# Gated compressed, selected and windowed attention followed by a top-two expert network

A Trainium2 kernel in raw Bass, and a series of changes to it. Each change is traced through the code, then its result is given.

Each trip over the batch normalises an image of 1024 tokens, forms a compressed, a block-selected and a windowed attention branch, mixes them through gates, and adds a feed-forward layer of eight experts weighted by a top-two router. The tensor queue fills eight PSUM banks in the order of `psum_plan`, and the scalar and vector queues empty them, while Pool gathers windows and blocks and does part of the windowed softmax. Every bank has a `bank_full` and a `bank_read` semaphore whose counts come from `filled`, `free_for` and `copied`. Many dependences inside the vector queue go through `link`, which increments `dve_done` and waits for it, 70 times a trip. In the expert loop the two slots of `xe` carry the scaled input from the vector queue to the tensor queue.

## The inputs

The reference program's inputs, by name, type and shape:

~~~text
x: float32 [4, 128, 32, 32]
L0_conv_qkv_cmp_w: float32 [128, 384]
L0_conv_qkv_cmp_b: float32 [384]
L0_conv_qkv_slc_w: float32 [128, 384]
L0_conv_qkv_slc_b: float32 [384]
L0_conv_cmpk_w1: float32 [2048, 256]
L0_conv_cmpk_b1: float32 [256]
L0_conv_cmpk_w2: float32 [256, 128]
L0_conv_cmpk_b2: float32 [128]
L0_conv_cmpv_w1: float32 [2048, 256]
L0_conv_cmpv_b1: float32 [256]
L0_conv_cmpv_w2: float32 [256, 128]
L0_conv_cmpv_b2: float32 [128]
L0_conv_pos_embed: float32 [1, 16, 128]
L0_conv_win_qkv_w: float32 [128, 384]
L0_conv_win_qkv_b: float32 [384]
L0_conv_win_proj_w: float32 [128, 128]
L0_conv_win_proj_b: float32 [128]
L0_conv_win_bias_table: float32 [169, 4]
L0_conv_proj_cmp_w: float32 [128, 128]
L0_conv_proj_cmp_b: float32 [128]
L0_conv_proj_slc_w: float32 [128, 128]
L0_conv_proj_slc_b: float32 [128]
L0_conv_gate_w1: float32 [128, 32]
L0_conv_gate_b1: float32 [32]
L0_conv_gate_w2: float32 [32, 3]
L0_conv_gate_b2: float32 [3]
L0_ffn_Wr: float32 [128, 8]
L0_ffn_br: float32 [8]
L0_ffn_ln_g: float32 [8, 128]
L0_ffn_ln_b: float32 [8, 128]
L0_ffn_W1: float32 [8, 128, 512]
L0_ffn_b1: float32 [8, 512]
L0_ffn_W2: float32 [8, 512, 128]
L0_ffn_b2: float32 [8, 128]
~~~

## The kernel

This version passes the check below. Parts that the changes do not touch are left out, as marked.

~~~python
import concourse.bass as bass
from concourse import mybir
from contextlib import ExitStack
F32 = mybir.dt.float32
U32 = mybir.dt.uint32
ALU = mybir.AluOpType
ACT = mybir.ActivationFunctionType
AX = mybir.AxisListType
B, C, H, W = 4, 128, 32, 32
N = H * W
NT = N // 128
HEADS, HD = 4, 32
SCALE = HD ** -0.5
KS = 4
NPOS = KS * KS
NBH = (H - KS) // 2 + 1
NB = NBH * NBH
M0, M1 = 128, NB - 128
NSEL = 16
NBLK = (H // KS) * (W // KS)
WS = 7
GRID = 5
WTOK = WS * WS
GH = C // 4
WIN_DMAS = 16 * (2 + 2 * WTOK)
NWIN = GRID * GRID
NPAIR = (NWIN + 1) // 2
NGRP = (NPAIR + 1) // 2
E, HF = 8, 512
HC = HF // 128
EPS_C, EPS_T = 1e-6, 1e-5
O_LAG = 6
PW_LAG, OW_LAG = 2, 3
SEL_STEP = NGRP - 1
WPARTS = [(0, 10), (10, 10), (20, 5)]
COLS = ["bq_c", "bk_c", "bv_c", "bq_s", "bk_s", "bv_s", "bq_w", "bk_w", "b1k0", "b1k1", "b1v0", "b1v1",
        "b2k", "gate_b1", "gate_b2", "br", "m0", "m1"]
COL = {n: i for i, n in enumerate(COLS)}
COL_B1 = len(COLS)
COL_G = COL_B1 + E * HC
COL_LB = COL_G + E
COL_POS = COL_LB + E
NCOL = COL_POS + NPOS
ROW_BVW, ROW_B2V, ROW_PROJ, ROW_IOTA = 0, 128, 256, 640
NROW = 648
def psum_plan():
    plan, uses, at = {}, [0] * 8, [0]
    def fill(*names, pair=False):
        if pair and at[0] % 2:
            at[0] += 1
        for name in names:
            bank = at[0] % 8
            plan[name] = (bank, uses[bank])
            uses[bank] += 1
            at[0] += 1
# ... lines 56 to 59 left out
    for s in "cs":
        for t in range(NT + 1):
            if t < NT:
                fill(f"S{s}{t}a", f"S{s}{t}b", pair=True)
            if t >= 1:
                fill(f"T{s}{t - 1}a", f"T{s}{t - 1}b")
# ... lines 66 to 92 left out
def pairs_of(g):
    return [p for p in (2 * g, 2 * g + 1) if p < NPAIR]
def pair_rows(p):
    return 64 * (len(windows_of(p)) - 1) + WTOK
def group_shape(g):
    return HEADS * len(pairs_of(g)), pair_rows(2 * g)
def windows_of(p):
    return [w for w in (2 * p, 2 * p + 1) if w < NWIN]
def build(nc, x, wqkv_c, wqkv_s, wqkv_w, w1k, w1v, w2k, w2v, gate_w1, gate_w2, projs, wr, fw1, fw2, fb2,
          bias_tab, cols_d, rows_d, ident_d, out):
    plan, uses = psum_plan()
    DVE_LINKS = 70
    with ExitStack() as ctx:
        def sb(name, shape, dt=F32):
            return ctx.enter_context(nc.sbuf_tensor(name, shape, dt))
        def sem(name):
            return ctx.enter_context(nc.semaphore(name))
# ... lines 110 to 128 left out
        def col(name, p0=0, p1=128):
            return cols[p0:p1, COL[name]:COL[name] + 1]
# ... lines 131 to 160 left out
        R = sb("R", [128, 2 * HEADS * N])
        PT = R[:, :].rearrange("p (a h n) -> p a h n", a=2, h=HEADS)
        at = [0]
        def part(n):
            at[0] += n
            return R[:, at[0] - n:at[0]]
# ... lines 167 to 191 left out
        Z = sb("Z", [128, 2, HEADS])
# ... lines 193 to 210 left out
        ps = ctx.enter_context(nc.psum_tensor("ps", [128, 8 * 512], F32))
# ... lines 212 to 230 left out
        def bank(name):
            k = plan[name][0]
            return ps[:, 512 * k:512 * k + 512]
        def free_for(b, name):
            k, n = plan[name]
            return bank_read[k], b * uses[k] + n
        def filled(b, name):
            k, n = plan[name]
            return bank_full[k], b * uses[k] + n + 1
        def copied(b, name):
            k, n = plan[name]
            return bank_read[k], b * uses[k] + n + 1
        def full_sem(name):
            return bank_full[plan[name][0]]
        def read_sem(name):
            return bank_read[plan[name][0]]
        def window(w):
            r, c = divmod(w, GRID)
            return WS * r, min(WS, H - WS * r), WS * c, min(WS, W - WS * c)
# ... lines 250 to 287 left out
        def _(pool):
# ... lines 289 to 292 left out
            gp.memset(gw2_sb[:, :], 0.0).then_inc(zeroed, 1)
            gp.memset(wbias[:, :, :], 0.0).then_inc(zeroed, 1)
            pool.wait_ge(zeroed, 5)
            pool.dma_start(gw1_sb[:, 0:GH], gate_w1).then_inc(win_in, 16)
            pool.dma_start(gw2_sb[0:GH, :], gate_w2).then_inc(win_in, 16)
            side = 2 * WS - 1
            for j in range(2):
                for rq in range(WS):
                    for cq in range(WS):
                        p = 64 * j + WS * rq + cq
                        r0, c0 = WS - 1 - rq, WS - 1 - cq
                        pool.dma_start(wbias[p:p + 1, :, :].rearrange("p h (a c) -> p h a c", a=WS),
                                       bias_tab[:, r0:r0 + WS, c0:c0 + WS].unsqueeze(0)).then_inc(win_in, 16)
            gp.memset(kbdw[:, :, :], 0.0).then_inc(zeroed, 1)
            gp.memset(kbd[:, :, :], 0.0).then_inc(zeroed, 1)
            with pool.Fori(0, B) as b:
                def inverse_root(k):
                    pool.wait_ge(var_ready, b * 3 + k + 1)
                    gp.tensor_tensor(rstd[:, :], vpe[:, :], minus_half[:, :], ALU.pow).then_inc(rstd_ready, 1)
                inverse_root(0)
                pool.wait_ge(*copied(b, "xh0"))
                pool.wait_ge(*copied(b, "xh1"))
                pool.nop(nofuse=True)
                for wr in range(GRID):
                    nr = min(WS, H - WS * wr)
                    for wc, nw in ((0, GRID - 1), (GRID - 1, 1)):
                        ncol = WS if wc == 0 else W - WS * wc
                        last = gp.tensor_copy(
                            xwin[:, GRID * wr + wc:GRID * wr + wc + nw, :].rearrange("p w (r c) -> p w r c", r=WS)[:, :, 0:nr, 0:ncol],
                            xhatT[:, WS * wr:WS * wr + nr, WS * wc:WS * wc + nw * ncol].rearrange("p r (w c) -> p w r c", w=nw))
                last.then_inc(xwin_ready, 1)
                for br in range(H // KS):
                    last = gp.tensor_copy(
                        xblk[:, 8 * br:8 * br + 8, :].rearrange("p k (r c) -> p k r c", r=KS),
                        xhatT[:, KS * br:KS * br + KS, :].rearrange("p r (k c) -> p k r c", c=KS))
                last.then_inc(xblk_ready, 1)
                def select_tokens():
                    pool.wait_ge(xblk_ready, b + 1)
                    pool.wait_ge(sel_ready, b + 1)
                    pool.nop(nofuse=True)
                    for i in range(NSEL):
                        idx = pool.value_load(topc[0:1, i:i + 1], min_val=0, max_val=NBLK - 1)
                        last = gp.tensor_copy(xg[:, i, :], xblk[:, bass.ds(idx, 1), :].rearrange("p a s -> p (a s)"))
                    last.then_inc(xg_ready, 1)
                for g in range(NGRP + 1):
                    if g < NGRP:
                        n, np_ = group_shape(g)
                        pool.wait_ge(wmax_ready, b * NGRP + g + 1)
                        v = tw[0:np_, g % 3, 0:n * WTOK].rearrange("p (a m) -> p a m", m=WTOK)
                        gp.tensor_tensor(v, v, nmw[0:np_, g % 3, 0:n].unsqueeze(2).to_broadcast([np_, n, WTOK]),
                                         ALU.add).then_inc(wsub_ready, 1)
                    if g >= 1:
                        n, np_ = group_shape(g - 1)
                        k = (g - 1) % 3
                        pool.wait_ge(wrz_ready, b * NGRP + g)
                        v = ew[0:np_, k, 0:n * WTOK].rearrange("p (a m) -> p a m", m=WTOK)
                        gp.tensor_tensor(v, v, rZw[0:np_, k, 0:n].unsqueeze(2).to_broadcast([np_, n, WTOK]),
                                         ALU.mult).then_inc(wprob_ready, 1)
                    if g == 3:
                        select_tokens()
                inverse_root(1)
                inverse_root(2)
# ... lines 355 to 399 left out
                def exps(s, base, t, m):
                    act.wait_ge(max_ready, b * 2 * NT + base + t + 1)
                    for h in range(HEADS):
                        name = f"S{s}{t}{'ab'[h // 2]}"
                        last = sc.activation(Pb[:, t % 2, h, 0:m], bank(name)[:, (h % 2) * m:(h % 2) * m + m], ACT.Exp,
                                             bias=nmx[:, t % 2, h:h + 1], accum_out=Z[:, t % 2, h:h + 1])
                        if h % 2:
                            last.then_inc(read_sem(name), 1)
                def second_chunk(s, t, m1):
                    name = f"T{s}{t}b"
                    act.wait_ge(*filled(b, name))
                    dst = PT[0:m1, 1, :, 128 * t:128 * t + 128]
                    src = bank(name)[0:m1, :].rearrange("p (h n) -> p h n", h=HEADS)
                    if s == "c":
                        sc.activation(dst, src, ACT.Copy, accum_out=impacc[0:m1, 1, t:t + 1]).then_inc(read_sem(name), 1)
                    else:
                        sc.activation(dst, src, ACT.Copy).then_inc(read_sem(name), 1)
# ... lines 417 to 463 left out
                          .then_inc(read_sem(f"h{i}_{c}"), 1)
                for i in range(2):
                    act.wait_ge(*filled(b, f"out{i}"))
                    sc.activation(xo[:, 512 * i:512 * i + 512], bank(f"out{i}"), ACT.Copy)\
                      .then_inc(read_sem(f"out{i}"), 1)
                act.wait_ge(*copied(b, "out0"))
                act.wait_ge(*copied(b, "out1"))
                act.dma_start(out[bass.ds(b, 1), :, :].rearrange("a p n -> (a p) n"), xo).then_inc(out_done, 16)
        @block.vector
        def _(dve):
            ve = nc.vector
            ve.memset(ps[:, :], 0.0).then_inc(psum_zeroed, 1)
            with dve.Fori(0, B) as b:
                links = [0]
                def link(ins):
                    links[0] += 1
                    ins.then_inc(dve_done, 1)
                    dve.wait_ge(dve_done, b * DVE_LINKS + links[0])
                def normalise(k, src, dst, eps, ready):
                    for t in range(NT):
                        last = ve.bn_stats(stats[:, t, :], src[:, t, :])
                    link(last)
                    dve.nop(nofuse=True)
                    for t in range(NT):
                        last = ve.bn_aggr(mv[:, t, :], stats[:, t, :])
                    link(last)
                    ve.tensor_scalar(vpe[:, :], mv[:, :, 1], eps, None, ALU.add).then_inc(var_ready, 1)
                    dve.wait_ge(rstd_ready, b * 3 + k + 1)
                    for t in range(NT):
                        last = ve.tensor_scalar(dst[:, t, :], src[:, t, :], mv[:, t, 0:1], rstd[:, t:t + 1],
                                                ALU.subtract, ALU.mult)
                        if t % 4 == 3:
                            last.then_inc(ready, 1)
                dve.wait_ge(const_in, 48)
                dve.wait_ge(*copied(b, "xt0"))
                dve.wait_ge(*copied(b, "xt1"))
                normalise(0, x_tok, xhat_tok, EPS_C, xhat_tok_ready)
                dve.wait_ge(*copied(b, "kc0"))
                dve.wait_ge(*copied(b, "kc1"))
                for s in range(NPOS):
                    r, c = divmod(s, KS)
                    ve.tensor_scalar(kp[:, s, :].rearrange("p (r c) -> p r c", r=NBH),
                                     kcT[:, r:r + 2 * NBH - 1:2, c:c + 2 * NBH - 1:2],
                                     cols[:, COL_POS + s:COL_POS + s + 1], None, ALU.add).then_inc(kp_ready, 1)
                for i in range(2):
# ... lines 509 to 511 left out
                def queries(name, bias):
                    for i in range(2):
                        dve.wait_ge(*filled(b, f"{name}{i}"))
                        ve.tensor_scalar(qT[:, 512 * i:512 * i + 512], bank(f"{name}{i}"), col(bias), SCALE,
                                         ALU.add, ALU.mult).then_inc(read_sem(f"{name}{i}"), 1)
# ... lines 517 to 537 left out
                def maxima(s, t, m):
                    dve.wait_ge(*filled(b, f"S{s}{t}a"))
                    dve.wait_ge(*filled(b, f"S{s}{t}b"))
                    k = plan[f"S{s}{t}a"][0]
                    v = ps[:, 512 * k:512 * k + 1024].rearrange("p (a n) -> p a n", a=2)[:, :, 0:2 * m]
                    ve.tensor_reduce(nmx[:, t % 2, :].rearrange("p (a h) -> p a h", a=2),
                                     v.rearrange("p a (h m) -> p a h m", h=2), AX.X, ALU.max, negate=True)\
                      .then_inc(max_ready, 1)
                def divide(s, t, m):
                    dve.wait_ge(*copied(b, f"S{s}{t}b"))
                    link(ve.reciprocal(rZ[:, t % 2, :], Z[:, t % 2, :]))
                    for h in range(HEADS):
                        last = ve.tensor_scalar(Pb[:, t % 2, h, 0:m], Pb[:, t % 2, h, 0:m], rZ[:, t % 2, h:h + 1],
                                                None, ALU.mult)
                    last.then_inc(prob_ready, 1)
                def first_chunk(s, t):
                    name = f"T{s}{t}a"
                    dve.wait_ge(*filled(b, name))
                    dst = PT[:, 0, :, 128 * t:128 * t + 128]
                    src = bank(name).rearrange("p (h n) -> p h n", h=HEADS)
                    if s == "c":
                        ve.tensor_scalar(dst, src, 1.0, None, ALU.mult, ALU.add,
                                         accum_out=impacc[:, 0, t:t + 1]).then_inc(read_sem(name), 1)
                    else:
                        ve.tensor_copy(dst, src).then_inc(read_sem(name), 1)
                def branch_output(s, i, dst):
                    dve.wait_ge(*filled(b, f"O{s}{i}"))
                    ve.tensor_copy(dst[:, 512 * i:512 * i + 512], bank(f"O{s}{i}")).then_inc(read_sem(f"O{s}{i}"), 1)
                def tiles(s, m, dst):
                    for t in range(NT + 2):
                        if t < NT:
                            maxima(s, t, m)
                        if t >= 2:
                            first_chunk(s, t - 2)
                        if 1 <= t <= NT:
                            divide(s, t - 1, m)
                        if t == O_LAG + 1:
                            branch_output(s, 0, dst)
                tiles("c", NB, ocT)
                dve.wait_ge(*copied(b, f"Tc{NT - 1}a"))
                dve.wait_ge(*copied(b, f"Tc{NT - 1}b"))
                ve.tensor_reduce(impcol[:, 0:1], impacc[:, 0, :], AX.X, ALU.add)
                ve.tensor_reduce(impcol[0:M1, 1:2], impacc[0:M1, 1, :], AX.X, ALU.add).then_inc(impcol_ready, 1)
                queries("qs", "bq_s")
                branch_output("c", 1, ocT)
                def top_blocks():
                    dve.wait_ge(*filled(b, "imp"))
                    ve.tensor_copy(imprun[0:1, 0, :], bank("imp")[0:1, 0:NB]).then_inc(read_sem("imp"), 1)
                    dve.wait_ge(*copied(b, "imp"))
                    dve.nop(nofuse=True)
                    link(ve.max(top[0:1, 0:8], imprun[0:1, 0, :]))
                    dve.nop(nofuse=True)
                    ve.max_index(topi[0:1, 0:8], top[0:1, 0:8], imprun[0:1, 0, :])
                    link(ve.match_replace(imprun[0:1, 1, :], top[0:1, 0:8], imprun[0:1, 0, :], -1.0))
                    dve.nop(nofuse=True)
                    link(ve.max(top[0:1, 8:16], imprun[0:1, 1, :]))
                    dve.nop(nofuse=True)
                    link(ve.max_index(topi[0:1, 8:16], top[0:1, 8:16], imprun[0:1, 1, :]))
                    ve.tensor_scalar(topc[0:1, :], topi[0:1, :], float(NBLK - 1), None, ALU.min).then_inc(sel_ready, 1)
                def flip(name, bias):
                    dve.wait_ge(*filled(b, name))
                    ve.tensor_scalar(kdup[:, :, :, :],
                                     bank(name)[:, 0:NSEL * NPOS].rearrange("p (k s) -> p k s", s=NPOS)
                                     .unsqueeze(2).to_broadcast([128, NSEL, 2, NPOS]),
                                     col(bias), None, ALU.add).then_inc(read_sem(name), 1)
                    dve.wait_ge(*copied(b, name))
                    link(ve.transpose(kflip[:, :, :, :].rearrange("p k a s -> p (k a s)"),
                                      kdup[:, :, :, :].rearrange("p k a s -> p (k a s)")))
                    link(ve.tensor_scalar(khalf[:, :, :], kflip[:, :, 0, :], col("m0"), None, ALU.mult))
                def selected_keys():
                    flip("ks", "bk_s")
                    for h in range(HEADS):
                        p0, p1 = HD * h, HD * h + HD
                        last = ve.scalar_tensor_tensor(
                            out=kbd[p0:p1, h, :].rearrange("p (k i) -> p k i", i=NPOS), in0=kflip[p0:p1, :, 1, :],
                            scalar=col("m1", p0, p1), in1=khalf[p0:p1, :, :], op0=ALU.mult, op1=ALU.add)
                    last.then_inc(kbd_sel_ready, 1)
                    dve.wait_ge(kbd_sel_ready, b + 1)
                def selected_values():
                    flip("vs", "bv_s")
                    ve.scalar_tensor_tensor(
                        out=vselT[:, :].rearrange("p (k i) -> p k i", i=NPOS), in0=kflip[:, :, 1, :],
                        scalar=col("m1"), in1=khalf[:, :, :], op0=ALU.mult, op1=ALU.add).then_inc(vselT_ready, 1)
                dve.wait_ge(win_in, WIN_DMAS)
                for g in range(NGRP + OW_LAG):
                    if g < NGRP:
# ... lines 624 to 639 left out
                        ve.tensor_reduce(nmw[0:np_, k, 0:n], tw[0:np_, k, 0:m].rearrange("p (a m) -> p a m", m=WTOK),
                                         AX.X, ALU.max, negate=True).then_inc(wmax_ready, 1)
                    if g == 0:
                        top_blocks()
# ... lines 644 to 661 left out
                    if g == SEL_STEP + 1:
                        selected_keys()
                    if g == SEL_STEP + 2:
                        selected_values()
                tiles("s", 256, osT)
                branch_output("s", 1, osT)
                for t in range(NT):
                    dve.wait_ge(*filled(b, f"pj{t}"))
                    ve.tensor_tensor(pj[:, t % 2, :], bank(f"pj{t}")[:, 0:3 * C], rows[:, ROW_PROJ:ROW_PROJ + 3 * C],
                                     ALU.add).then_inc(read_sem(f"pj{t}"), 1)
                    dve.wait_ge(*copied(b, f"pj{t}"))
                    for i in range(3):
                        link(ve.scalar_tensor_tensor(
                            out=t_tok[:, t, :], in0=pj[:, t % 2, C * i:C * i + C], scalar=gtok[:, t, i:i + 1],
                            in1=(t_tok if i else x_tok)[:, t, :], op0=ALU.mult, op1=ALU.add))
                normalise(1, t_tok, xt_tok, EPS_T, xt_ready)
                dve.wait_ge(xt_ready, b * 2 + 2)
                normalise(2, xt_tok, xn_tok, EPS_T, xn_ready)
                dve.wait_ge(*filled(b, "rt"))
                ve.tensor_copy(lg[:, :, :].rearrange("p t e -> p (t e)"), bank("rt")[:, 0:NT * E])\
                  .then_inc(read_sem("rt"), 1)
                dve.wait_ge(*copied(b, "rt"))
                dve.nop(nofuse=True)
                for t in range(NT):
                    last = ve.max(lmax[:, t, :], lg[:, t, :])
                link(last)
                ve.tensor_tensor(ldif[:, 0, :], lmax[:, :, 1], lmax[:, :, 0], ALU.subtract).then_inc(ldif_ready, 1)
                for t in range(NT):
                    last = ve.max_index(lidx[:, t, :], lmax[:, t, :], lg[:, t, :])
                link(last)
                link(ve.tensor_copy(lidxf[:, :, :], lidx[:, :, 0:2]))
                for i in range(2):
                    last = ve.tensor_tensor(oneh[:, i, :, :],
                                            rows[:, ROW_IOTA:ROW_IOTA + E].unsqueeze(1).to_broadcast([128, NT, E]),
                                            lidxf[:, :, i:i + 1].to_broadcast([128, NT, E]), ALU.is_equal)
                dve.wait_ge(lexp_ready, b + 1)
                link(ve.tensor_scalar(ldif[:, 2, :], ldif[:, 1, :], 1.0, None, ALU.add))
                link(ve.reciprocal(wtop[:, 0, :], ldif[:, 2, :]))
                link(ve.tensor_tensor(wtop[:, 1, :], wtop[:, 0, :], ldif[:, 1, :], ALU.mult))
                for i in range(2):
                    last = ve.tensor_tensor(oneh[:, i, :, :], oneh[:, i, :, :],
                                            wtop[:, i, :].unsqueeze(2).to_broadcast([128, NT, E]), ALU.mult)
                link(last)
                ve.tensor_tensor(wtok[:, :, :], oneh[:, 0, :, :], oneh[:, 1, :, :], ALU.add).then_inc(wtok_ready, 1)
                dve.wait_ge(wtok_ready, b + 1)
                for i in range(2):
                    dve.wait_ge(*filled(b, f"be{i}"))
                    ve.tensor_tensor(acc[:, 4 * i:4 * i + 4, :].rearrange("p t c -> p (t c)"), bank(f"be{i}"),
                                     t_tok[:, 4 * i:4 * i + 4, :].rearrange("p t c -> p (t c)"), ALU.add)\
                      .then_inc(read_sem(f"be{i}"), 1)
                for i in range(2 * E + 2):
                    if i < 2 * E:
                        half, e = divmod(i, E)
                        dve.wait_ge(*copied(b, f"tn{half}"))
                        if i >= 2:
                            dve.wait_ge(*filled(b, f"h{i - 1}_0"))
                        ve.tensor_scalar(xe[:, i % 2, :], xnT[:, 512 * half:512 * half + 512],
                                         cols[:, COL_G + e:COL_G + e + 1], cols[:, COL_LB + e:COL_LB + e + 1],
                                         ALU.mult, ALU.add).then_inc(xe_ready, 1)
                    if i >= 2:
                        half, e = divmod(i - 2, E)
                        dve.wait_ge(*filled(b, f"y{i - 2}"))
                        dve.wait_ge(*copied(b, f"y{i - 3}" if i > 2 else "be1"))
                        for j in range(4):
                            t = 4 * half + j
                            last = ve.scalar_tensor_tensor(
                                out=acc[:, t, :], in0=bank(f"y{i - 2}")[:, C * j:C * j + C], scalar=wtok[:, t, e:e + 1],
                                in1=acc[:, t, :], op0=ALU.mult, op1=ALU.add)
                        last.then_inc(read_sem(f"y{i - 2}"), 1)
                assert links[0] == DVE_LINKS, links[0]
        @block.tensor
        def _(pe):
            mm, tr = nc.tensor.matmul, nc.tensor.transpose
            with pe.Fori(0, B) as b:
                def transposes(name, srcs, k, m):
                    pe.wait_ge(*free_for(b, name))
                    for j, src in enumerate(srcs):
                        last = tr(bank(name)[0:m, k * j:k * j + k], src, ident[0:k, 0:k])
                    last.then_inc(full_sem(name), 1)
# ... lines 741 to 749 left out
                def project(name, weights, rhs, n, m=128):
                    pe.wait_ge(*free_for(b, name))
                    dst = bank(name)[0:m, 0:n]
                    mm(dst, weights, rhs, start=True, stop=True).then_inc(full_sem(name), 1)
                def pixels(i):
                    return xhatT[:, 16 * i:16 * i + 16, :]
                for i in range(2):
                    pe.wait_ge(*copied(b, f"xh{i}"))
                    project(f"kc{i}", qkvc_sb[:, C:2 * C], pixels(i), 512)
                for i in range(2):
                    project(f"vc{i}", qkvc_sb[:, 2 * C:3 * C], pixels(i), 512)
                for i in range(2):
                    project(f"qc{i}", qkvc_sb[:, 0:C], pixels(i), 512)
                pe.wait_ge(win_in, WIN_DMAS)
                for i in range(2):
                    project(f"gh{i}", gw1_sb[:, :], pixels(i), 512)
                pe.wait_ge(xwin_ready, b + 1)
                for name, k in (("kw", 1), ("qw", 0)):
                    for i, (w0, nw) in enumerate(WPARTS):
                        project(f"{name}{i}", qkvw_sb[:, C * k:C * k + C], xwin[:, w0:w0 + nw, :], nw * WTOK)
                for i in range(2):
                    pe.wait_ge(*copied(b, f"gh{i}"))
                    project(f"gz{i}", gw2_sb[:, :], gh[:, 512 * i:512 * i + 512], 512, m=3)
                for i in range(2):
                    pe.wait_ge(*copied(b, f"gz{i}"))
                pe.wait_ge(*free_for(b, "gt"))
                pe.nop(nofuse=True)
                for t in range(NT):
                    last = tr(bank("gt")[:, 3 * t:3 * t + 3], gz[0:3, 128 * t:128 * t + 128], ident[0:3, 0:3])
                last.then_inc(full_sem("gt"), 1)
                pe.wait_ge(wk_in, 16)
                pe.wait_ge(*free_for(b, "mk0"))
                pe.wait_ge(*free_for(b, "mk1"))
                for s in range(NPOS):
                    pe.wait_ge(kp_ready, b * NPOS + s + 1)
                    for a in range(2):
                        last = mm(bank(f"mk{a}")[:, 0:NB], w1k_sb[:, s, C * a:C * a + C], kp[:, s, :],
                                  start=(s == 0), stop=(s == NPOS - 1))
                        if s == NPOS - 1:
                            last.then_inc(full_sem(f"mk{a}"), 1)
                pe.wait_ge(wv_in, 16)
                for i in range(2):
                    pe.wait_ge(*copied(b, f"vc{i}"))
                for a in range(2):
                    pe.wait_ge(*free_for(b, f"mv{a}"))
                    for s in range(NPOS):
                        r, c = divmod(s, KS)
                        last = mm(bank(f"mv{a}")[:, 0:NB],
                                  w1v_sb[:, s, C * a:C * a + C], vcT[:, r:r + 2 * NBH - 1:2, c:c + 2 * NBH - 1:2],
# ... lines 799 to 807 left out
                for g in range(NGRP):
                    pe.wait_ge(*free_for(b, f"vw{g}"))
                    for w in range(4 * g, min(4 * g + 4, NWIN)):
                        last = mm(bank(f"vw{g}")[0:WTOK, C * (w % 4):C * (w % 4) + C], xwin[:, w, :],
                                  qkvw_sb[:, 2 * C:3 * C], start=True, stop=True)
                    last.then_inc(full_sem(f"vw{g}"), 1)
                for a in range(2):
# ... lines 815 to 821 left out
                def branch_output(s, i, chunks):
                    for k in "ab":
                        pe.wait_ge(*copied(b, f"T{s}{4 * i + 3}{k}"))
                    name = f"O{s}{i}"
                    pe.wait_ge(*free_for(b, name))
                    for a, m in enumerate(chunks):
                        for h in range(HEADS):
                            last = mm(bank(name)[HD * h:HD * h + HD, :], v_sb[0:m, a, HD * h:HD * h + HD],
                                      PT[0:m, a, h, 512 * i:512 * i + 512], start=(a == 0), stop=(a == 1))
                    last.then_inc(full_sem(name), 1)
                def tiles(s, base, chunks):
                    mk = sum(chunks)
                    for t in range(NT + 1):
                        if t < NT:
                            for k in range(2):
                                name = f"S{s}{t}{'ab'[k]}"
                                pe.wait_ge(*free_for(b, name))
                                mm(bank(name)[:, 0:2 * mk], qT[:, 128 * t:128 * t + 128],
                                   kbd[:, 2 * k:2 * k + 2, 0:mk], start=True, stop=True).then_inc(full_sem(name), 1)
                        if t >= 1:
                            pe.wait_ge(prob_ready, b * 2 * NT + base + t)
                            for a, m in enumerate(chunks):
                                name = f"T{s}{t - 1}{'ab'[a]}"
                                transposes(name, [Pb[:, (t - 1) % 2, h, M0 * a:M0 * a + m] for h in range(HEADS)], 128, m)
                        if t == O_LAG:
                            branch_output(s, 0, chunks)
                pe.wait_ge(*copied(b, "qc1"))
                pe.wait_ge(*copied(b, "k2"))
                pe.wait_ge(*copied(b, "v2"))
                tiles("c", 0, (M0, M1))
                pe.wait_ge(tail_in, 64)
                for i in range(2):
                    project(f"qs{i}", qkvs_sb[:, 0:C], pixels(i), 512)
                branch_output("c", 1, (M0, M1))
                for i in range(len(WPARTS)):
                    pe.wait_ge(*copied(b, f"kw{i}"))
                    pe.wait_ge(*copied(b, f"qw{i}"))
                pe.wait_ge(*copied(b, f"vw{NGRP - 1}"))
                pe.nop(nofuse=True)
                for g in range(NGRP + OW_LAG):
                    if g < NGRP:
                        pe.wait_ge(*free_for(b, f"SW{g}"))
                        for i, p in enumerate(pairs_of(g)):
                            for j, w in enumerate(windows_of(p)):
                                last = mm(bank(f"SW{g}")[64 * j:64 * j + WTOK, HEADS * WTOK * i:HEADS * WTOK * (i + 1)],
                                          qwT[:, WTOK * w:WTOK * w + WTOK], kbdw[:, :, WTOK * w:WTOK * w + WTOK],
                                          start=True, stop=True)
                        last.then_inc(full_sem(f"SW{g}"), 1)
                    if g == 0:
                        pe.wait_ge(impcol_ready, b + 1)
                        pe.wait_ge(*free_for(b, "imp"))
                        mm(bank("imp")[0:1, 0:M0], impcol[:, 0:1], ident[:, :], start=True, stop=True)
                        mm(bank("imp")[0:1, M0:NB], impcol[0:M1, 1:2], ident[0:M1, 0:M1], start=True, stop=True)\
                            .then_inc(full_sem("imp"), 1)
                    if 0 <= g - PW_LAG < NGRP:
                        q = g - PW_LAG
                        pe.wait_ge(wprob_ready, b * NGRP + q + 1)
                        for i, p in enumerate(pairs_of(q)):
                            np_ = pair_rows(p)
                            pe.wait_ge(*free_for(b, f"PW{p}"))
                            pe.nop(nofuse=True)
                            for h in range(HEADS):
                                o = (HEADS * i + h) * WTOK
                                last = tr(bank(f"PW{p}")[0:WTOK, 128 * h:128 * h + np_],
                                          ew[0:np_, q % 3, o:o + WTOK], ident[0:np_, 0:np_])
                            last.then_inc(full_sem(f"PW{p}"), 1)
                    if 0 <= g - OW_LAG < NGRP:
                        q = g - OW_LAG
                        pe.wait_ge(*free_for(b, f"OW{q}"))
                        for i, p in enumerate(pairs_of(q)):
                            pe.wait_ge(*copied(b, f"PW{p}"))
                            pe.nop(nofuse=True)
                            for j, w in enumerate(windows_of(p)):
                                for h in range(HEADS):
                                    last = mm(bank(f"OW{q}")[HD * h:HD * h + HD, WTOK * (w % 4):WTOK * (w % 4) + WTOK],
                                              vw[:, w, HD * h:HD * h + HD], ptw[0:WTOK, p % 4, h, 64 * j:64 * j + WTOK],
                                              start=True, stop=True)
                        last.then_inc(full_sem(f"OW{q}"), 1)
                    if g == SEL_STEP:
                        pe.wait_ge(xg_ready, b + 1)
                        for name, k in (("ks", 1), ("vs", 2)):
                            project(name, qkvs_sb[:, C * k:C * k + C],
                                    xg[:, :, :].rearrange("p k s -> p (k s)"), NSEL * NPOS)
                pe.wait_ge(vselT_ready, b + 1)
                transposes("vt", [vselT[:, 128 * a:128 * a + 128] for a in range(2)], 128, 128)
                for i in range(2):
                    pe.wait_ge(*copied(b, f"qs{i}"))
                pe.wait_ge(kbd_sel_ready, b + 1)
                pe.wait_ge(*copied(b, "vt"))
                tiles("s", NT, (128, 128))
                branch_output("s", 1, (128, 128))
                pe.wait_ge(*copied(b, "Oc1"))
                pe.wait_ge(*copied(b, "Os1"))
                pe.wait_ge(*copied(b, f"OW{NGRP - 1}"))
                for t in range(NT):
                    name = f"pj{t}"
                    pe.wait_ge(*free_for(b, name))
                    for i, src in enumerate((ocT[:, 128 * t:128 * t + 128], osT[:, 128 * t:128 * t + 128],
                                             owT[:, 128 * t:128 * t + 128])):
                        last = mm(bank(name)[:, C * i:C * i + C], src, proj_sb[:, i, :], start=True, stop=True)
                    last.then_inc(full_sem(name), 1)
                for k, (name, src, ready) in enumerate((("tt", xt_tok, xt_ready), ("tn", xn_tok, xn_ready))):
                    for i in range(2):
                        pe.wait_ge(ready, b * 2 + i + 1)
                        transposes(f"{name}{i}", [src[:, 4 * i + j, :] for j in range(4)], 128, 128)
                for i in range(2):
                    pe.wait_ge(*copied(b, f"tt{i}"))
                    project(f"rl{i}", wr_sb[:, :], xtT[:, 512 * i:512 * i + 512], 512, m=E)
                for i in range(2):
                    pe.wait_ge(*copied(b, f"rl{i}"))
                pe.wait_ge(*free_for(b, "rt"))
                pe.nop(nofuse=True)
                for t in range(NT):
                    last = tr(bank("rt")[:, E * t:E * t + E], gz[0:E, 128 * t:128 * t + 128], ident[0:E, 0:E])
                last.then_inc(full_sem("rt"), 1)
                pe.wait_ge(wtok_ready, b + 1)
                for i in range(2):
                    transposes(f"wt{i}", [wtok[:, 4 * i + j, :] for j in range(4)], 128, E)
                for i in range(2):
                    pe.wait_ge(*copied(b, f"wt{i}"))
                    pe.wait_ge(*free_for(b, f"be{i}"))
                    for j in range(4):
                        t = 4 * i + j
                        last = mm(bank(f"be{i}")[:, C * j:C * j + C], gz[0:E, 128 * t:128 * t + 128], fb2_sb[:, :],
                                  start=True, stop=True)
                    last.then_inc(full_sem(f"be{i}"), 1)
                pe.wait_ge(ffn_in, 32)
                for i in range(2 * E + 1):
                    if i < 2 * E:
                        pe.wait_ge(xe_ready, b * 2 * E + i + 1)
                        for c in range(HC):
                            project(f"h{i}_{c}", fw1_sb[:, i % E, 128 * c:128 * c + 128], xe[:, i % 2, :], 512)
                    if i >= 1:
                        name = f"y{i - 1}"
# ... lines 956 to 966 left out
def kernel(**inputs):
# ... lines 968 to 972 left out
    def put(name, v):
        v = v.reshape(-1)
        cols[:v.size, COL[name]] = v
    L = C // NPOS
# ... lines 977 to 1021 left out
    aps = {k: nc.dram_tensor(k, v.shape, F32, kind="ExternalInput").ap() for k, v in arrays.items()}
    out = nc.dram_tensor("out", (B, C, N), F32, kind="ExternalOutput").ap()
# ... lines 1024 to 1027 left out
~~~

## The check

Each version is built for the chip and then run in the instruction-level simulator with its race detector on. The run must end, and the outputs must be finite and agree with the reference within bounds. A version can fail by a data race (a PSUM bank conflict among them), a semaphore race, a deadlock, NaN or inf, wrong values, a read of memory that it has not written, or a refusal by the build. The simulator fills memory that was never written with NaN and refuses most reads of bytes that still belong to an earlier tile.

## Change 1, to the kernel above

~~~diff
--- before.py
+++ after.py
@@ -312,7 +312,6 @@
                 inverse_root(0)
                 pool.wait_ge(*copied(b, "xh0"))
                 pool.wait_ge(*copied(b, "xh1"))
-                pool.nop(nofuse=True)
                 for wr in range(GRID):
                     nr = min(WS, H - WS * wr)
                     for wc, nw in ((0, GRID - 1), (GRID - 1, 1)):
@@ -329,7 +328,6 @@
                 def select_tokens():
                     pool.wait_ge(xblk_ready, b + 1)
                     pool.wait_ge(sel_ready, b + 1)
-                    pool.nop(nofuse=True)
                     for i in range(NSEL):
                         idx = pool.value_load(topc[0:1, i:i + 1], min_val=0, max_val=NBLK - 1)
                         last = gp.tensor_copy(xg[:, i, :], xblk[:, bass.ds(idx, 1), :].rearrange("p a s -> p (a s)"))
@@ -483,7 +481,6 @@
                     for t in range(NT):
                         last = ve.bn_stats(stats[:, t, :], src[:, t, :])
                     link(last)
-                    dve.nop(nofuse=True)
                     for t in range(NT):
                         last = ve.bn_aggr(mv[:, t, :], stats[:, t, :])
                     link(last)
@@ -584,14 +581,10 @@
                     dve.wait_ge(*filled(b, "imp"))
                     ve.tensor_copy(imprun[0:1, 0, :], bank("imp")[0:1, 0:NB]).then_inc(read_sem("imp"), 1)
                     dve.wait_ge(*copied(b, "imp"))
-                    dve.nop(nofuse=True)
                     link(ve.max(top[0:1, 0:8], imprun[0:1, 0, :]))
-                    dve.nop(nofuse=True)
                     ve.max_index(topi[0:1, 0:8], top[0:1, 0:8], imprun[0:1, 0, :])
                     link(ve.match_replace(imprun[0:1, 1, :], top[0:1, 0:8], imprun[0:1, 0, :], -1.0))
-                    dve.nop(nofuse=True)
                     link(ve.max(top[0:1, 8:16], imprun[0:1, 1, :]))
-                    dve.nop(nofuse=True)
                     link(ve.max_index(topi[0:1, 8:16], top[0:1, 8:16], imprun[0:1, 1, :]))
                     ve.tensor_scalar(topc[0:1, :], topi[0:1, :], float(NBLK - 1), None, ALU.min).then_inc(sel_ready, 1)
                 def flip(name, bias):
@@ -681,7 +674,6 @@
                 ve.tensor_copy(lg[:, :, :].rearrange("p t e -> p (t e)"), bank("rt")[:, 0:NT * E])\
                   .then_inc(read_sem("rt"), 1)
                 dve.wait_ge(*copied(b, "rt"))
-                dve.nop(nofuse=True)
                 for t in range(NT):
                     last = ve.max(lmax[:, t, :], lg[:, t, :])
                 link(last)
@@ -713,8 +705,6 @@
                     if i < 2 * E:
                         half, e = divmod(i, E)
                         dve.wait_ge(*copied(b, f"tn{half}"))
-                        if i >= 2:
-                            dve.wait_ge(*filled(b, f"h{i - 1}_0"))
                         ve.tensor_scalar(xe[:, i % 2, :], xnT[:, 512 * half:512 * half + 512],
                                          cols[:, COL_G + e:COL_G + e + 1], cols[:, COL_LB + e:COL_LB + e + 1],
                                          ALU.mult, ALU.add).then_inc(xe_ready, 1)
@@ -773,7 +763,6 @@
                 for i in range(2):
                     pe.wait_ge(*copied(b, f"gz{i}"))
                 pe.wait_ge(*free_for(b, "gt"))
-                pe.nop(nofuse=True)
                 for t in range(NT):
                     last = tr(bank("gt")[:, 3 * t:3 * t + 3], gz[0:3, 128 * t:128 * t + 128], ident[0:3, 0:3])
                 last.then_inc(full_sem("gt"), 1)
@@ -857,7 +846,6 @@
                     pe.wait_ge(*copied(b, f"kw{i}"))
                     pe.wait_ge(*copied(b, f"qw{i}"))
                 pe.wait_ge(*copied(b, f"vw{NGRP - 1}"))
-                pe.nop(nofuse=True)
                 for g in range(NGRP + OW_LAG):
                     if g < NGRP:
                         pe.wait_ge(*free_for(b, f"SW{g}"))
@@ -879,7 +867,6 @@
                         for i, p in enumerate(pairs_of(q)):
                             np_ = pair_rows(p)
                             pe.wait_ge(*free_for(b, f"PW{p}"))
-                            pe.nop(nofuse=True)
                             for h in range(HEADS):
                                 o = (HEADS * i + h) * WTOK
                                 last = tr(bank(f"PW{p}")[0:WTOK, 128 * h:128 * h + np_],
@@ -890,7 +877,6 @@
                         pe.wait_ge(*free_for(b, f"OW{q}"))
                         for i, p in enumerate(pairs_of(q)):
                             pe.wait_ge(*copied(b, f"PW{p}"))
-                            pe.nop(nofuse=True)
                             for j, w in enumerate(windows_of(p)):
                                 for h in range(HEADS):
                                     last = mm(bank(f"OW{q}")[HD * h:HD * h + HD, WTOK * (w % 4):WTOK * (w % 4) + WTOK],
@@ -930,7 +916,6 @@
                 for i in range(2):
                     pe.wait_ge(*copied(b, f"rl{i}"))
                 pe.wait_ge(*free_for(b, "rt"))
-                pe.nop(nofuse=True)
                 for t in range(NT):
                     last = tr(bank("rt")[:, E * t:E * t + E], gz[0:E, 128 * t:128 * t + 128], ident[0:E, 0:E])
                 last.then_inc(full_sem("rt"), 1)
~~~

The change deletes every `nop(nofuse=True)` shown on the Pool, vector and tensor queues, and the vector queue's wait on `filled(b, f"h{i - 1}_0")` before it writes `xe`. Two things are to be checked: whether each write of `xe[:, i % 2, :]` follows the last matmul that reads that slot's earlier contents, and whether every `bn_aggr` in `normalise` starts only after the `bn_stats` writes to `stats` have completed.

Vector trip `i` writes slot `i % 2` of `xe` and increments `xe_ready`. The tensor queue waits for `b * 2 * E + i + 1` and then reads that slot in four matmuls, `h{i}_0` to `h{i}_3`. Slot 0 is written at `i = 0` and again at `i = 2`. Between these writes the vector queue meets only `dve.wait_ge(*copied(b, f"tn{half}"))` with `half` 0, a count already reached before the first write. The wait on `filled(b, f"y{i - 2}")` needs `i >= 2` and stands after the write in that trip. No wait covers the first write or the `h0` matmuls.

`stats` is written by eight `bn_stats`. The eighth passes through `link`, which increments `dve_done` and waits for it ahead of all eight `bn_aggr`, and the vector queue is a strict FIFO, so this place holds.

The write at `i = 2` is therefore unordered against the write at `i = 0`, and it can replace the first expert's input while `h0_0` to `h0_3` still read it.

Verdict: it fails with a data race.

Result: the version failed with a data race.

~~~text
RaceCondition: Single-core race (core 0)
WRITE(R) without proper synchronization with prior op WRITE(R) which is DVE instruction #369, but this WRITE is only synchronized with DVE instructions through #366.
Prior Instruction I-1937 : DVE TensorScalarPtr wait:S[bank_read3]>=R[DVE_tmp_1786] out=[dt.float32@R_set+4096:[[8192, 128], [1, 512]]] in=[dt.float32@R_set+6144:[[8192, 128], [1, 512]], dt.float32@cols_set+50:[[82, 128], [1, 1]], dt.float32@cols_set+58:[[82, 128], [1, 1]]] op0=AluOpType.mult reverse0=False op1=AluOpType.add reverse1=False apply_transpose=False is_tensor_scalar_addr=False is_scalar_tensor_tensor=False is_tensor_tensor_scan=False negate_second_output=False  update:S[xe_ready]++1
[cut]
~~~

## Change 2, to the kernel above

~~~diff
--- before.py
+++ after.py
@@ -312,7 +312,6 @@
                 inverse_root(0)
                 pool.wait_ge(*copied(b, "xh0"))
                 pool.wait_ge(*copied(b, "xh1"))
-                pool.nop(nofuse=True)
                 for wr in range(GRID):
                     nr = min(WS, H - WS * wr)
                     for wc, nw in ((0, GRID - 1), (GRID - 1, 1)):
@@ -329,7 +328,6 @@
                 def select_tokens():
                     pool.wait_ge(xblk_ready, b + 1)
                     pool.wait_ge(sel_ready, b + 1)
-                    pool.nop(nofuse=True)
                     for i in range(NSEL):
                         idx = pool.value_load(topc[0:1, i:i + 1], min_val=0, max_val=NBLK - 1)
                         last = gp.tensor_copy(xg[:, i, :], xblk[:, bass.ds(idx, 1), :].rearrange("p a s -> p (a s)"))
@@ -483,7 +481,6 @@
                     for t in range(NT):
                         last = ve.bn_stats(stats[:, t, :], src[:, t, :])
                     link(last)
-                    dve.nop(nofuse=True)
                     for t in range(NT):
                         last = ve.bn_aggr(mv[:, t, :], stats[:, t, :])
                     link(last)
@@ -584,14 +581,10 @@
                     dve.wait_ge(*filled(b, "imp"))
                     ve.tensor_copy(imprun[0:1, 0, :], bank("imp")[0:1, 0:NB]).then_inc(read_sem("imp"), 1)
                     dve.wait_ge(*copied(b, "imp"))
-                    dve.nop(nofuse=True)
                     link(ve.max(top[0:1, 0:8], imprun[0:1, 0, :]))
-                    dve.nop(nofuse=True)
                     ve.max_index(topi[0:1, 0:8], top[0:1, 0:8], imprun[0:1, 0, :])
                     link(ve.match_replace(imprun[0:1, 1, :], top[0:1, 0:8], imprun[0:1, 0, :], -1.0))
-                    dve.nop(nofuse=True)
                     link(ve.max(top[0:1, 8:16], imprun[0:1, 1, :]))
-                    dve.nop(nofuse=True)
                     link(ve.max_index(topi[0:1, 8:16], top[0:1, 8:16], imprun[0:1, 1, :]))
                     ve.tensor_scalar(topc[0:1, :], topi[0:1, :], float(NBLK - 1), None, ALU.min).then_inc(sel_ready, 1)
                 def flip(name, bias):
@@ -773,7 +766,6 @@
                 for i in range(2):
                     pe.wait_ge(*copied(b, f"gz{i}"))
                 pe.wait_ge(*free_for(b, "gt"))
-                pe.nop(nofuse=True)
                 for t in range(NT):
                     last = tr(bank("gt")[:, 3 * t:3 * t + 3], gz[0:3, 128 * t:128 * t + 128], ident[0:3, 0:3])
                 last.then_inc(full_sem("gt"), 1)
@@ -857,7 +849,6 @@
                     pe.wait_ge(*copied(b, f"kw{i}"))
                     pe.wait_ge(*copied(b, f"qw{i}"))
                 pe.wait_ge(*copied(b, f"vw{NGRP - 1}"))
-                pe.nop(nofuse=True)
                 for g in range(NGRP + OW_LAG):
                     if g < NGRP:
                         pe.wait_ge(*free_for(b, f"SW{g}"))
@@ -879,7 +870,6 @@
                         for i, p in enumerate(pairs_of(q)):
                             np_ = pair_rows(p)
                             pe.wait_ge(*free_for(b, f"PW{p}"))
-                            pe.nop(nofuse=True)
                             for h in range(HEADS):
                                 o = (HEADS * i + h) * WTOK
                                 last = tr(bank(f"PW{p}")[0:WTOK, 128 * h:128 * h + np_],
@@ -890,7 +880,6 @@
                         pe.wait_ge(*free_for(b, f"OW{q}"))
                         for i, p in enumerate(pairs_of(q)):
                             pe.wait_ge(*copied(b, f"PW{p}"))
-                            pe.nop(nofuse=True)
                             for j, w in enumerate(windows_of(p)):
                                 for h in range(HEADS):
                                     last = mm(bank(f"OW{q}")[HD * h:HD * h + HD, WTOK * (w % 4):WTOK * (w % 4) + WTOK],
@@ -930,7 +919,6 @@
                 for i in range(2):
                     pe.wait_ge(*copied(b, f"rl{i}"))
                 pe.wait_ge(*free_for(b, "rt"))
-                pe.nop(nofuse=True)
                 for t in range(NT):
                     last = tr(bank("rt")[:, E * t:E * t + E], gz[0:E, 128 * t:128 * t + 128], ident[0:E, 0:E])
                 last.then_inc(full_sem("rt"), 1)
~~~

The change deletes the `nop(nofuse=True)` after waits on the Pool, vector and tensor queues, except the one before the `ve.max` calls on `lg`. Two things are to be checked: whether each `max` and `max_index` in `top_blocks` reads `imprun` and `top` only after their writers have completed, and whether all `HEADS` transposes into `PW{p}` stay behind the waits on `wprob_ready` and `free_for`.

The `tensor_copy` into `imprun[0:1, 0, :]` increments `read_sem("imp")`, and `dve.wait_ge(*copied(b, "imp"))` asks for that increment ahead of the first `max`. Each `link` then increments `dve_done` from a writer and waits for it: the first `max` before `top[0:1, 0:8]` is read, `match_replace` before `imprun[0:1, 1, :]` is read, the second `max` before the second `max_index`. The vector queue is a strict FIFO, so every reader stays behind its wait.

Pool's multiplication into `ew` increments `wprob_ready` once per group, and the tensor queue waits for `b * NGRP + q + 1`, then for `free_for(b, f"PW{p}")`. Both waits precede the four transposes. The Trainium skill's page "PSUM — Partial Sum Buffer" says that matmuls start and complete in program order, and a transpose is a matmul. In F32, which `ps` holds, a matmul loads its own stationary operand, so no weight load runs ahead. The increment on the fourth transpose covers all four.

The other deleted nops likewise leave their waits ahead of the first reader, and the later readers follow it in their queue's order.

Verdict: it passes the check.

Result: the version passed the check.

## Change 3, to the kernel above

~~~diff
--- before.py
+++ after.py
@@ -584,14 +584,10 @@
                     dve.wait_ge(*filled(b, "imp"))
                     ve.tensor_copy(imprun[0:1, 0, :], bank("imp")[0:1, 0:NB]).then_inc(read_sem("imp"), 1)
                     dve.wait_ge(*copied(b, "imp"))
-                    dve.nop(nofuse=True)
                     link(ve.max(top[0:1, 0:8], imprun[0:1, 0, :]))
-                    dve.nop(nofuse=True)
                     ve.max_index(topi[0:1, 0:8], top[0:1, 0:8], imprun[0:1, 0, :])
                     link(ve.match_replace(imprun[0:1, 1, :], top[0:1, 0:8], imprun[0:1, 0, :], -1.0))
-                    dve.nop(nofuse=True)
                     link(ve.max(top[0:1, 8:16], imprun[0:1, 1, :]))
-                    dve.nop(nofuse=True)
                     link(ve.max_index(topi[0:1, 8:16], top[0:1, 8:16], imprun[0:1, 1, :]))
                     ve.tensor_scalar(topc[0:1, :], topi[0:1, :], float(NBLK - 1), None, ALU.min).then_inc(sel_ready, 1)
                 def flip(name, bias):
@@ -681,7 +677,6 @@
                 ve.tensor_copy(lg[:, :, :].rearrange("p t e -> p (t e)"), bank("rt")[:, 0:NT * E])\
                   .then_inc(read_sem("rt"), 1)
                 dve.wait_ge(*copied(b, "rt"))
-                dve.nop(nofuse=True)
                 for t in range(NT):
                     last = ve.max(lmax[:, t, :], lg[:, t, :])
                 link(last)
~~~

The change deletes five `dve.nop(nofuse=True)` from the vector queue, four in `top_blocks` and one before the `ve.max` calls on `lg`. Two things are to be checked: whether each `max`, `max_index` and `match_replace` in `top_blocks` reads `imprun` and `top` only after their writers have completed, and whether all `NT` `ve.max` calls read `lg` only after the copy out of `rt` has completed.

`imprun[0:1, 0, :]` has one writer, the `tensor_copy` that increments `read_sem("imp")`, and `dve.wait_ge(*copied(b, "imp"))` precedes the first `max`. That `max` writes `top[0:1, 0:8]` under `link`, so its `dve_done` count is awaited before `max_index` and `match_replace`. Each of those two runs as a value load and a search, both queued behind that wait. `match_replace` writes `imprun[0:1, 1, :]` under its own `link`, ahead of the second `max`, whose `link` in turn precedes the second `max_index`. Every reader has its writer's completion awaited in front of it.

The copy out of `rt` fills `lg` with `NT * E` = 64 columns in one instruction and increments `read_sem("rt")`. `dve.wait_ge(*copied(b, "rt"))` follows it and precedes all eight `ve.max`. The Trainium skill's page "VectorE: DVE Perf Modes" asks for a semaphore on a read after a write on this engine, and this wait is one. The queue is a strict FIFO, so calls two to eight cannot pass the first.

Verdict: it passes the check.

Result: the version passed the check.

## Change 4, to the kernel above

~~~diff
--- before.py
+++ after.py
@@ -329,7 +329,6 @@
                 def select_tokens():
                     pool.wait_ge(xblk_ready, b + 1)
                     pool.wait_ge(sel_ready, b + 1)
-                    pool.nop(nofuse=True)
                     for i in range(NSEL):
                         idx = pool.value_load(topc[0:1, i:i + 1], min_val=0, max_val=NBLK - 1)
                         last = gp.tensor_copy(xg[:, i, :], xblk[:, bass.ds(idx, 1), :].rearrange("p a s -> p (a s)"))
@@ -483,7 +482,6 @@
                     for t in range(NT):
                         last = ve.bn_stats(stats[:, t, :], src[:, t, :])
                     link(last)
-                    dve.nop(nofuse=True)
                     for t in range(NT):
                         last = ve.bn_aggr(mv[:, t, :], stats[:, t, :])
                     link(last)
@@ -681,7 +679,6 @@
                 ve.tensor_copy(lg[:, :, :].rearrange("p t e -> p (t e)"), bank("rt")[:, 0:NT * E])\
                   .then_inc(read_sem("rt"), 1)
                 dve.wait_ge(*copied(b, "rt"))
-                dve.nop(nofuse=True)
                 for t in range(NT):
                     last = ve.max(lmax[:, t, :], lg[:, t, :])
                 link(last)
@@ -713,8 +710,6 @@
                     if i < 2 * E:
                         half, e = divmod(i, E)
                         dve.wait_ge(*copied(b, f"tn{half}"))
-                        if i >= 2:
-                            dve.wait_ge(*filled(b, f"h{i - 1}_0"))
                         ve.tensor_scalar(xe[:, i % 2, :], xnT[:, 512 * half:512 * half + 512],
                                          cols[:, COL_G + e:COL_G + e + 1], cols[:, COL_LB + e:COL_LB + e + 1],
                                          ALU.mult, ALU.add).then_inc(xe_ready, 1)
@@ -879,7 +874,6 @@
                         for i, p in enumerate(pairs_of(q)):
                             np_ = pair_rows(p)
                             pe.wait_ge(*free_for(b, f"PW{p}"))
-                            pe.nop(nofuse=True)
                             for h in range(HEADS):
                                 o = (HEADS * i + h) * WTOK
                                 last = tr(bank(f"PW{p}")[0:WTOK, 128 * h:128 * h + np_],
@@ -890,7 +884,6 @@
                         pe.wait_ge(*free_for(b, f"OW{q}"))
                         for i, p in enumerate(pairs_of(q)):
                             pe.wait_ge(*copied(b, f"PW{p}"))
-                            pe.nop(nofuse=True)
                             for j, w in enumerate(windows_of(p)):
                                 for h in range(HEADS):
                                     last = mm(bank(f"OW{q}")[HD * h:HD * h + HD, WTOK * (w % 4):WTOK * (w % 4) + WTOK],
@@ -930,7 +923,6 @@
                 for i in range(2):
                     pe.wait_ge(*copied(b, f"rl{i}"))
                 pe.wait_ge(*free_for(b, "rt"))
-                pe.nop(nofuse=True)
                 for t in range(NT):
                     last = tr(bank("rt")[:, E * t:E * t + E], gz[0:E, 128 * t:128 * t + 128], ident[0:E, 0:E])
                 last.then_inc(full_sem("rt"), 1)
~~~

The change deletes six of the Pool, vector and tensor queues' `nop(nofuse=True)` and the vector queue's wait on `filled(b, f"h{i - 1}_0")` before it writes `xe`. Two things are to be checked: whether every `value_load` of `topc` in `select_tokens` stays behind the wait on `sel_ready`, and whether each write of `xe[:, i % 2, :]` follows the last matmul that reads that slot's earlier contents.

`topc` is written by the `tensor_scalar` that increments `sel_ready`, once per trip of `b`, and `pool.wait_ge(sel_ready, b + 1)` is now the line directly before the loop. The Pool sequencer reads its instructions in order, so the first `value_load` cannot pass that wait and the other fifteen come after it. This place holds.

The expert loop writes `xe[:, i % 2, :]` for `i` from 0 to 15, and `h{i}_0` to `h{i}_3` read it. From `i = 3` on, the preceding vector trip has waited on a `y` bank whose step the tensor queue reaches after the four projections of trip `i - 2`. At `i = 2` no such wait has run: trip 1 fails `if i >= 2`, and trip 2 waits for `y0` only after writing. Its one earlier wait, `copied(b, f"tn{half}")`, repeats the count that trip 0 already had.

So the write at `i = 2` lands in slot 0 with nothing new awaited since the write at `i = 0`: neither that write nor the four `h0` matmuls are known to be complete.

Verdict: it fails with a data race.

Result: the version failed with a data race.

~~~text
RaceCondition: Single-core race (core 0)
WRITE(R) without proper synchronization with prior op WRITE(R) which is DVE instruction #369, but this WRITE is only synchronized with DVE instructions through #366.
Prior Instruction I-1942 : DVE TensorScalarPtr wait:S[bank_read3]>=R[DVE_tmp_1791] out=[dt.float32@R_set+4096:[[8192, 128], [1, 512]]] in=[dt.float32@R_set+6144:[[8192, 128], [1, 512]], dt.float32@cols_set+50:[[82, 128], [1, 1]], dt.float32@cols_set+58:[[82, 128], [1, 1]]] op0=AluOpType.mult reverse0=False op1=AluOpType.add reverse1=False apply_transpose=False is_tensor_scalar_addr=False is_scalar_tensor_tensor=False is_tensor_tensor_scan=False negate_second_output=False  update:S[xe_ready]++1
[cut]
~~~
